# A change to a kernel

A Trainium2 kernel in raw Bass. Each change is traced through the code before it is run; then its result is given, and at the end why.

## The inputs

From the reference program:

~~~python
kernel_name = 'mk_adj_resnorm_d4_adj_512_6e130a'
~~~

The reference program's inputs, by name, type and shape:

~~~text
x: float32 [128, 64, 512]
adj: int32 [64, 64]
L0_gnn_W: float32 [512, 1024]
L0_gnn_b: float32 [512]
L1_gnn_W_heads: float32 [4, 512, 512]
L1_gnn_a_heads: float32 [4, 1024]
L1_gnn_W_out: float32 [2048, 512]
L1_gnn_a_out: float32 [1024]
L1_gnn_w1: float32 [512, 512]
L1_gnn_b1: float32 [512]
L1_gnn_w2: float32 [512, 512]
L1_gnn_b2: float32 [512]
L1_gnn_ln_gamma: float32 [512]
L1_gnn_ln_beta: float32 [512]
L2_gnn_W: float32 [512, 512]
L2_gnn_a_src: float32 [512]
L2_gnn_a_dst: float32 [512]
L3_gnn_W: float32 [512, 512]
L3_gnn_a_src: float32 [512]
L3_gnn_a_dst: float32 [512]
~~~

## The kernel

This version passes the check below. Parts that the changes do not touch are left out, as marked.

~~~python
from contextlib import ExitStack
import concourse.bass as bass
from concourse import mybir
F32 = mybir.dt.float32
F32R = mybir.dt.float32r
I32 = mybir.dt.int32
ALU = mybir.AluOpType
ACT = mybir.ActivationFunctionType
AX_X = mybir.AxisListType.X
P = 128
D = 512
KC = D // P
NODES = 64
HEADS = 4
# ... lines 15 to 19 left out
def ge(eng, sem, value):
    if not isinstance(value, int) or value > 0:
        eng.wait_ge(sem, value)
# ... lines 23 to 26 left out
def product(nc, out, lhs, rhs, chunks, first=True, last=True):
# ... lines 28 to 34 left out
class Attention:
    def __init__(self, nc, ctx, name, heads, slope, scores_psum, turned_psum, mask=None, f_parts=1):
        def sb(n, shape, dt=F32):
            return ctx.enter_context(nc.sbuf_tensor(f"{name}_{n}", shape, dt))
        def sem(n):
            return ctx.enter_context(nc.semaphore(f"{name}_{n}"))
# ... lines 41 to 56 left out
        self.f_ready, self.diag_ready, self.scores_done = sem("f_ready"), sem("diag_ready"), sem("scores_done")
# ... lines 58 to 64 left out
    def pool_diag(self, nc, pool, t, i64):
        pool.wait_ge(self.f_ready, self.f_parts * t + (self.f_parts + 1) // 2)
        ge(pool, self.scores_done, t)
        shape = [P, self.heads, NODES]
        nc.gpsimd.tensor_tensor(self.diag[:], i64[:, None, :].to_broadcast(shape),
                                self.f[:, 0:self.heads, None].to_broadcast(shape),
                                ALU.mult).then_inc(self.diag_ready, 1)
# ... lines 72 to 76 left out
    def dve_before_exp(self, nc, dve, t, fill):
        shape = [P, self.heads, NODES]
        dve.wait_ge(self.scores_done, t + 1)
        dve.wait_ge(self.f_ready, self.f_parts * (t + 1))
# ... lines 81 to 96 left out
        nc.vector.reduce_max(self.peak[:], self.e2[:], AX_X).then_inc(self.peaked, 1)
        dve.wait_ge(self.peaked, t + 1)
        nc.vector.tensor_tensor(self.e1[:], self.e2[:], self.peak[:, :, None].to_broadcast(shape),
                                ALU.subtract).then_inc(self.shifted, 1)
# ... lines 101 to 111 left out
    def dve_after_exp(self, nc, dve, t, gate=None):
        dve.wait_ge(self.exp_ready, t + 1)
        if self.heads > 1:
            nc.vector.reduce_sum(self.total[:], self.ex[:], AX_X).then_inc(self.totalled, 1)
# ... lines 116 to 118 left out
        if gate is not None:
            dve.wait_ge(self.inverted, t + 1)
            nc.vector.tensor_tensor(self.inv[:], self.inv[:], gate[:], ALU.mult).then_inc(self.gated, 1)
# ... lines 122 to 139 left out
    def act_turned(self, nc, act, t):
# ... lines 141 to 143 left out
        for g in range(2):
            r = slice(g * NODES, (g + 1) * NODES)
            nc.scalar.copy(self.turned[r, :, r], self.turned_psum[r, :, r]).then_inc(self.turned_ready, 1)
class Norm:
    def __init__(self, nc, ctx, name, shifted=False):
        def sb(n, shape):
            return ctx.enter_context(nc.sbuf_tensor(f"{name}_{n}", shape, F32))
        def sem(n):
            return ctx.enter_context(nc.semaphore(f"{name}_{n}"))
# ... lines 153 to 170 left out
    def pool_rstd(self, nc, pool, t, used, consts):
# ... lines 172 to 181 left out
        if self.shifted:
            pool.wait_ge(self.rstd_ready, t + 1)
            pool.wait_ge(self.less_ready, t + 1)
            nc.gpsimd.tensor_tensor(self.shift[:], self.less[:], self.rstd[:], ALU.mult
                                    ).then_inc(self.shift_ready, 1)
def gnn_stack_kernel(nc, x, adj, W0T, b0, Wh, ah, Wo, ao, w1, b1, w2, b2, gamma, beta,
                     W2, a2s, a2d, W3, a3s, a3d, out):
    B, N, _ = x.shape
    T = B * N // P
    x_rows = x.rearrange("b n d -> (b n) d")
    out_rows = out.rearrange("b n d -> (b n) d")
    x1_rows = nc.dram_tensor("x1_scratch", (B * N, D), F32).ap()
    att_rows = nc.dram_tensor("att_scratch", (T * P, D), F32).ap()
    def rows(dram, t):
        return dram[bass.ts(t, P), :]
    def chunked(w):
        return w.rearrange("(c p) n -> p c n", p=P)
    with ExitStack() as top:
        def sb(n, shape, dt=F32):
            return top.enter_context(nc.sbuf_tensor(n, shape, dt))
        def sem(n):
            return top.enter_context(nc.semaphore(n))
        NQ = 2 * HEADS * KC
        held = top.enter_context(ExitStack())
        ident = sb("ident", [P, P])
# ... lines 207 to 210 left out
        i64 = sb("i64", [P, NODES])
        norm_consts = sb("norm_consts", [P, 3])
        fill1 = sb("fill1", [P, 1])
# ... lines 214 to 219 stand in the diff
        stage_loaded = sem("stage_loaded")
        with ExitStack() as ctx:
            def sb(n, shape, dt=F32):
                return ctx.enter_context(nc.sbuf_tensor(n, shape, dt))
            def sem(n):
                return ctx.enter_context(nc.semaphore(n))
            XR, UN = 4, 4
# ... lines 227 to 237 stand in the diff
            xb = sb("xb", [P, D])
            wj = sb("wj", [P, D])
            z = sb("z", [P, D])
# ... lines 241 to 261 stand in the diff
            xT_done, xT_hi_ready, xT_lo_ready, wj_done, wj_ready, wi_done, nb_done = (
                sem("x0T_done"), sem("x0T_hi_ready"), sem("x0T_lo_ready"), sem("wj_done"), sem("wj_ready"),
# ... lines 264 to 269 left out
            block = ctx.enter_context(nc.Block())
# ... lines 271 to 273 left out
            def groups(eng, step):
# ... lines 275 to 281 left out
                    group(G, True)
                for G in range(HEADS + 2, T // GROUP):
# ... lines 284 to 299 stand in the diff
                    late = isinstance(G, int) and G >= HEADS
                    if q is not None and r == 0:
                        ge(sp, v_part, 2 * q)
                        for k in range(2):
                            a = ((a2d, a2s), (a3d, a3s))[G - HEADS][k] if late else ah[
                                bass.ds(G, 1), k * D:(k + 1) * D].rearrange("a o -> (a o)")
                            sp.dma_start(a_pair[:, k, :], a.partition_broadcast(P)).then_inc(pair_loaded, 16)
                    if q is not None and r % 2 == 0:
                        ge(sp, v_part, 2 * q)
                        source = (W2, W3)[G - HEADS][q % KC * P:(q % KC + 1) * P, :] if late else rows(Wh_rows, q)
                        sp.dma_start(v_stage[:], source).then_inc(v_loaded, 16)
                    sp.wait_ge(x1_ready, t + 1)
                    sp.dma_start(rows(x1_rows, t), x1[r % 2][:]).then_inc(x1_out[r % 2], 16)
                    if not isinstance(t, int) or t + XR < T:
                        sp.dma_start(xt[r % XR][:], rows(x_rows, t + XR)).then_inc(loaded[r % XR], 16)
                groups(sp, step)
                for b in range(2):
                    sp.wait_ge(x1_out[b], 16 * T // 2)
            @block.gpsimd
# ... lines 319 to 325 stand in the diff
                nc.gpsimd.memset(fill1[:], MASKED_L1).then_inc(consts_set, 1)
                nc.gpsimd.memset(ones[:], 1.0).then_inc(consts_set, 1)
                pool.wait_ge(zeros_set, 4)
                for g in range(2):
                    r = slice(g * NODES, (g + 1) * NODES)
                    pool.wait_ge(zeros_set, 4 + g)
                    nc.gpsimd.memset(same_graph[r, r], 1.0).then_inc(consts_set, 1)
                    pool.wait_ge(consts_set, 6 + g)
                    nc.gpsimd.affine_select(out=i64[:], in_=i64[:], compare_op=ALU.not_equal, fill=1.0,
                                            base=-g * NODES, pattern=[[-1, NODES]], channel_multiplier=1
                                            ).then_inc(zeros_set, 1)
                pool.wait_ge(zeros_set, 6)
# ... lines 338 to 344 stand in the diff
                def split_hi(q):
                    pool.wait_ge(stage_loaded, 16 * q + 16)
                    nc.gpsimd.tensor_copy(big_hi[:, bass.ds(q, 1), :], stage[:, None, :]
                                          ).then_inc(big_hi_ready, 1)
                def split_lo(q):
                    pool.wait_ge(big_hi_ready, q + 1)
                    nc.gpsimd.tensor_tensor(big_lo[:, bass.ds(q, 1), :], stage[:, None, :],
                                            big_hi[:, bass.ds(q, 1), :].bitcast(F32), ALU.subtract
                                            ).then_inc(big_lo_ready, 1)
                def tile(t, r):
                    pool.wait_ge(loaded[r], count(t, r))
                    ge(pool, own_ready, t)
                    nc.gpsimd.tensor_tensor(xb[:], xt[r][:], db[:], ALU.add).then_inc(xb_ready, 1)
# ... lines 358 to 373 left out
                    four(k, Wo, NQ // 2)
            @block.scalar
# ... lines 376 to 386 stand in the diff
                    nc.scalar.copy(xT[b][0][:], turn[b][:]).then_inc(xT_hi_ready, 1)
                def step(t, b, more=True):
# ... lines 389 to 392 left out
                    nc.scalar.copy(wj[:], wj_psum[:]).then_inc(wj_ready, 1)
                step(0, 0)
                step(1, 1)
                with act.Fori(1, T // 2 - 1) as g:
                    step(g * 2, 0)
                    step(g * 2 + 1, 1)
                step(T - 2, 0)
# ... lines 400 to 406 stand in the diff
                nc.vector.reduce_sum(deg[:], adj_f[:], AX_X).then_inc(setup_step, 1)
# ... lines 408 to 421 stand in the diff
                def x_lo(t, b):
                    dve.wait_ge(xT_hi_ready, t + 1)
                    nc.vector.tensor_tensor(xT[b][1][:], turn[b][:], xT[b][0][:].bitcast(F32), ALU.subtract
                                            ).then_inc(xT_lo_ready, 1)
# ... lines 426 to 436 stand in the diff
                        x_lo(t + 1, 1 - b)
                    dve.wait_ge(xb_ready, t + 1)
                    dve.wait_ge(wi_done, t + 1)
                    ge(dve, x1_ready, t)
                    nc.vector.scalar_tensor_tensor(z[:], wi_psum[b][:], deg[:], xb[:], ALU.mult, ALU.add
# ... lines 442 to 444 left out
                    nc.vector.tensor_tensor(z[:], nb_psum[b][:], z[:], ALU.add).then_inc(z_ready, 1)
# ... lines 446 to 448 left out
                    if q is not None and b == 1:
                        dve.wait_ge(pair_loaded, pairs(q, r))
                        dve.wait_ge(v_loaded, 16 * q + 16)
                        for k in range(2):
# ... lines 453 to 455 left out
                            nc.vector.tensor_tensor_reduce(
                                out=junk[:], in0=v_stage[:], in1=a_pair[:, k, :], scale=1.0, scalar=0.0,
                                op0=ALU.mult, op1=ALU.add,
# ... lines 459 to 464 left out
                    nc.vector.tensor_scalar(x1[b][:], z[:], norm.mv[:, 0:1], norm.rstd[:],
                                            ALU.subtract, ALU.mult).then_inc(x1_ready, 1)
# ... lines 467 to 470 left out
            def _(pe):
                def turn_x(t, r):
                    pe.wait_ge(loaded[r % XR], count(t, r % XR))
                    ge(pe, xT_lo_ready, t - 1)
                    for c in range(KC):
                        ins = nc.tensor.transpose(turn[r % 2][:, c, :], xt[r % XR][:, c * P:(c + 1) * P], ident[:])
                    ins.then_inc(xT_done, 1)
                def products(t, r):
# ... lines 479 to 482 left out
                    for part in range(2):
                        if isinstance(t, int) and t == 0:
                            pe.wait_ge(w0_lo_ready, part + 1)
                        chunks = [(c, KC + c) for c in range(2 * part, 2 * part + 2)]
                        ins = product(nc, wj_psum[:], xT[b], w0, chunks, first=part == 0, last=part == 1)
                    ins.then_inc(wj_done, 1)
                    ge(pe, own_ready, t - 1)
                    for part in range(2):
                        if isinstance(t, int) and t == 0:
                            pe.wait_ge(w0_lo_ready, part + 3)
                        chunks = [(c, c) for c in range(2 * part, 2 * part + 2)]
                        ins = product(nc, wi_psum[b][:], xT[b], w0, chunks, first=part == 0, last=part == 1)
                    ins.then_inc(wi_done, 1)
                    pe.wait_ge(wj_ready, t + 1)
                    ge(pe, z_ready, t - 1)
# ... lines 498 to 504 stand in the diff
                    turn_x(r + 1, r + 1)
                    products(r, r)
                with pe.Fori(1, T // UN - 1) as g:
# ... lines 508 to 514 left out
                for r in range(UN):
                    if r < UN - 1:
                        turn_x(T - UN + r + 1, r + 1)
                    products(T - UN + r, r)
        with ExitStack() as ctx:
            def sb(n, shape, dt=F32):
                return ctx.enter_context(nc.sbuf_tensor(n, shape, dt))
            def sem(n):
                return ctx.enter_context(nc.semaphore(n))
            def pb(n, shape):
                return ctx.enter_context(nc.psum_tensor(n, shape, F32))
# ... lines 526 to 532 left out
            attT = sb("attT", [P, D])
            junk = sb("junk", [P, D])
# ... lines 535 to 542 stand in the diff
            smallp = pb("smallp", [P, D])
            up = [pb(f"up{b}", [P, D]) for b in range(3)]
            U_HEAD, U_OUT = [0, 1, 2, 0], 1
            SO, SH, ST = NODES, P, 3 * P
            first_sem = sem("first_of_layer1")
            at = Attention(nc, ctx, "ah", HEADS, SLOPE_L1, smallp[:, SH:SH + HEADS * NODES], turn[:],
                           mask=mask1, f_parts=NV)
            ao_ = Attention(nc, ctx, "ao", 1, SLOPE_L1, smallp[:, SO:SO + NODES],
# ... lines 551 to 562 left out
            block = ctx.enter_context(nc.Block())
            def run(eng, step):
# ... lines 565 to 567 left out
                with eng.Fori(3, T - 1) as n:
                    step(n, True, True, True)
                step(T - 1, True, True, True)
                step(T, False, True, True)
                step(T + 1, False, False, True)
            @block.sync
            def _(sp):
                sp.dma_start(xin[:], rows(x1_rows, 0)).then_inc(xin_loaded, 16)
                sp.dma_start(ao_row[:], ao.partition_broadcast(P).rearrange("p (k o) -> p k o", o=D)
                             ).then_inc(a_loaded, 16)
                def store(t):
                    sp.wait_ge(att_ready, t + 1)
                    sp.dma_start(rows(att_rows, t), attT[:]).then_inc(att_stored, 16)
                def load(n):
                    multiplied = NV * n
                    sp.wait_ge(terms_ready, multiplied)
                    sp.wait_ge(xT_done, n)
                    sp.dma_start(xin[:], rows(x1_rows, n)).then_inc(xin_loaded, 16)
                for n in range(3):
                    load(n + 1)
# ... lines 588 to 594 stand in the diff
            def _(pool):
                nc.gpsimd.sem_clear(layer0_sems)
                at.pool_zero(nc)
                ao_.pool_zero(nc)
                def products_of(t, ks):
                    for k in ks:
# ... lines 601 to 603 left out
                        ge(pool, at.f_ready, NV * t + k - TR + 1)
                        nc.gpsimd.tensor_tensor(terms[:, k % TR, :], xin[:], v_row[:, k, :], ALU.mult
                                                ).then_inc(terms_ready, 1)
                def step(n, heads, sums, outs):
                    more = heads and not (isinstance(n, int) and n == T - 1)
                    if heads:
                        at.pool_diag(nc, pool, n, i64)
# ... lines 611 to 618 left out
                    if heads:
                        at.pool_prob(nc, pool, n)
                    if more:
                        products_of(n + 1, range(5, NV))
                products_of(0, range(NV))
                run(pool, step)
            @block.scalar
            def _(act):
                def x_hi(t):
                    act.wait_ge(xT_done, t + 1)
                    ge(act, wh_done, 4 * t)
                    nc.scalar.copy(xT[0][:], turn[:]).then_inc(xT_hi_ready, 1)
                def dots(t, ks):
                    for k in ks:
# ... lines 633 to 636 left out
                        act.wait_ge(terms_ready, NV * t + k + 1)
                        nc.scalar.activation(terms[:, k % TR, :], terms[:, k % TR, :], ACT.Identity,
                                             accum_out=at.f[:, k:k + 1]).then_inc(at.f_ready, 1)
                def head(n, h, heads, sums, between=None):
# ... lines 641 to 647 left out
                    if heads:
                        act.wait_ge(wh_done, 4 * n + h + 1)
                        ge(act, u_done, 4 * (n - 1) + h + 1)
                        nc.scalar.copy(wh[:, h, :], whp[h % 2][:]).then_inc(wh_ready, 1)
# ... lines 652 to 656 left out
                def step(n, heads, sums, outs):
                    more = heads and not (isinstance(n, int) and n == T - 1)
                    head(n, 0, heads, sums, between=lambda: dots(n, range(HEADS, NV)) if heads else None)
                    if outs:
# ... lines 661 to 663 left out
                        nc.scalar.copy(who[:], wop[:]).then_inc(who_ready, 1)
# ... lines 665 to 684 left out
                    if outs:
                        act.wait_ge(uo_done, n - 1)
                        ge(act, att_ready, n - 2)
                        act.wait_ge(ao_.f_ready, n - 1)
                        nc.scalar.activation(junk[:], up[U_OUT][:], ACT.Exp).then_inc(exo_ready, 1)
                x_hi(0)
                for k in range(NV):
                    act.wait_ge(v_spread, k + 1)
                    nc.scalar.copy(v_row[:, k, :], up[k % 2][:]).then_inc(v_ready, 1)
# ... lines 694 to 697 left out
            def _(dve):
                for k in range(NV):
                    h, half = k % HEADS, 1 - k // HEADS
                    ge(dve, v_spread, k - 1)
                    nc.vector.tensor_tensor(hv[k % 2][:].rearrange("p (c n) -> p c n", c=KC),
                                            ident[:, None, :].to_broadcast([P, KC, P]),
                                            v_cols[:, h * KC:(h + 1) * KC, half:half + 1]
                                            .to_broadcast([P, KC, P]), ALU.mult).then_inc(v_diag_ready, 1)
# ... lines 706 to 718 left out
                def low(k, h):
                    dve.wait_ge(hT_hi_ready, k + 1)
                    nc.vector.tensor_tensor(hT[h % 2][1][:].rearrange("p c n -> p (c n)"), hv[h % 2][:],
                                            hT[h % 2][0][:].bitcast(F32).rearrange("p c n -> p (c n)"),
                                            ALU.subtract).then_inc(hT_lo_ready, 1)
                def step(n, heads, sums, outs):
# ... lines 725 to 728 left out
                    if outs:
# ... lines 730 to 733 left out
                        nc.vector.tensor_tensor_reduce(
                            out=junk[:], in0=who[:], in1=ao_row[:, 0, :], scale=1.0, scalar=0.0,
                            op0=ALU.mult, op1=ALU.add, accum_out=ao_.f[:, 1:2]).then_inc(fo_part, 1)
                        dve.wait_ge(fo_part, n - 1)
                        nc.vector.tensor_tensor_reduce(
                            out=junk[:], in0=who[:], in1=ao_row[:, 1, :], scale=1.0, scalar=0.0,
                            op0=ALU.mult, op1=ALU.add, accum_out=ao_.f[:, 0:1]).then_inc(ao_.f_ready, 1)
# ... lines 741 to 770 left out
            def _(pe):
# ... lines 772 to 793 left out
                def out_part(k, h):
                    pe.wait_ge(hT_lo_ready, k + 1)
                    pe.wait_ge(hT_hi_ready, k + 1)
                    product(nc, wop[:], hT[h % 2], (big_hi, big_lo),
                            [(c, (HEADS + h) * KC + c) for c in range(KC)],
                            first=h == 0, last=h == HEADS - 1).then_inc(wo_done, 1)
                def step(n, heads, sums, outs):
# ... lines 801 to 804 left out
                    for h in range(HEADS):
                        if sums:
                            if h == 0:
                                pe.wait_ge(at.turned_ready, 2 * n)
# ... lines 809 to 830 left out
                    if heads:
                        if not (isinstance(n, int) and n == T - 1):
                            pe.wait_ge(xT_lo_ready, n + 2)
                        at.pe_turn(nc, pe, n, ident)
# ... lines 835 to 843 left out
                for k in range(NV):
# ... lines 845 to 854 left out
        with ExitStack() as ctx:
            def sb(n, shape, dt=F32):
                return ctx.enter_context(nc.sbuf_tensor(n, shape, dt))
            def sem(n):
                return ctx.enter_context(nc.semaphore(n))
            def pb(n, shape):
                return ctx.enter_context(nc.psum_tensor(n, shape, F32))
# ... lines 862 to 868 stand in the diff
            h1T = (sb("h1T_hi", [P, KC, P], F32R), sb("h1T_lo", [P, KC, P], F32R))
            x1 = [sb(f"x1r{b}", [P, D]) for b in range(2)]
# ... lines 871 to 884 left out
            n_y, n_1 = Norm(nc, ctx, "ny"), Norm(nc, ctx, "n1", shifted=True)
            class Gat:
                def __init__(self, name, q, base, tp):
                    self.q, self.turn = q, tp
                    self.att = Attention(nc, ctx, name, 1, SLOPE_L23, smallp[:, base:base + NODES],
                                         smallp[:, base + NODES:base + NODES + P]
                                         .rearrange("p (h n) -> p h n", h=1))
                    self.v_row = sb(name + "_v_row", [P, 2, D])
                    self.terms = sb(name + "_terms", [P, 2, D])
# ... lines 894 to 897 left out
                    self.norm = Norm(nc, ctx, name + "_n", shifted=True)
# ... lines 899 to 905 left out
                        sem(name + "_terms_ready"))
            g2 = Gat("g2", 2 * KC, 0, turn_2)
# ... lines 908 to 914 stand in the diff
                sem("att_hi_ready"), sem("att_lo_ready"), sem("h1_done"), sem("h1_ready"), sem("h1T_done"),
# ... lines 916 to 920 left out
            block = ctx.enter_context(nc.Block())
            def run(eng, step, ahead=0, behind=None):
                stop = T // R - (1 if ahead else 0)
# ... lines 924 to 931 left out
                for n in range(stop * R, T + 4):
                    step(n, n % R)
            def live(n, lag):
                return not isinstance(n, int) or 0 <= n - lag < T
            def pair(t, r):
# ... lines 937 to 949 stand in the diff
                    if live(n, 4):
                        sp.wait_ge(g3.x_ready, n - 3)
                        sp.dma_start(rows(out_rows, n - 4), res[:]).then_inc(res_stored, 16)
                    if live(n, 0) and live(n, -2):
                        sp.wait_ge(att_lo_ready, n + 1)
                        sp.wait_ge(att_turned, n + 1)
                        sp.dma_start(att[r % 2][:], rows(att_rows, n + 2)).then_inc(att_loaded[r % 2], 16)
                        sp.wait_ge(x1b_ready, n + 1)
                        sp.dma_start(x1[r % 2][:], rows(x1_rows, n + 2)).then_inc(x1_loaded[r % 2], 16)
                run(sp, step, ahead=2)
                sp.wait_ge(res_stored, 16 * T)
            @block.gpsimd
            def _(pool):
                g2.att.pool_zero(nc)
                g3.att.pool_zero(nc)
                def att_lo(t, r):
                    pool.wait_ge(att_hi_ready, t + 1)
                    nc.gpsimd.tensor_tensor(attS[r % 2][1][:].rearrange("p c n -> p (c n)"), att[r % 2][:],
                                            attS[r % 2][0][:].bitcast(F32).rearrange("p c n -> p (c n)"),
                                            ALU.subtract).then_inc(att_lo_ready, 1)
                def terms(g, t, k, x, ready):
# ... lines 971 to 973 left out
                    ge(pool, g.att.f_ready, 2 * t + k - 1)
                    nc.gpsimd.tensor_tensor(g.terms[:, k, :], x, g.v_row[:, k, :], ALU.mult
                                            ).then_inc(g.terms_ready, 1)
                def diag(g, t):
                    pool.wait_ge(g.att.f_ready, 2 * t + 1)
# ... lines 979 to 982 left out
                def step(n, r):
# ... lines 984 to 1008 left out
                    if live(n, 0):
                        if isinstance(n, int) and n == 0:
                            pool.wait_ge(rows_loaded, 64)
                        pool.wait_ge(x1_loaded[r % 2], pair(n, r))
# ... lines 1013 to 1018 left out
            def _(act):
                def att_hi(t, r):
                    act.wait_ge(att_loaded[r % 2], pair(t, r))
# ... lines 1022 to 1024 left out
                def x_hi(g, t):
                    act.wait_ge(g.xT_done, t + 1)
                    ge(act, g.wh_done, t)
                    nc.scalar.copy(g.xT[0][:], g.turn[:]).then_inc(g.xT_hi_ready, 1)
                def wh_out(g, t):
                    act.wait_ge(g.wh_done, t + 1)
                    ge(act, g.sums_done, t)
                    nc.scalar.copy(g.wh[:], bank_a[:]).then_inc(g.wh_ready, 1)
# ... lines 1033 to 1035 left out
                def dots(g, t):
                    ge(act, g.att.summed, t)
                    ge(act, g.att.diag_ready, t)
                    for k in range(2):
                        act.wait_ge(g.terms_ready, 2 * t + k + 1)
                        nc.scalar.activation(g.terms[:, k, :], g.terms[:, k, :], ACT.Identity,
                                             accum_out=g.att.f[:, k:k + 1]).then_inc(g.att.f_ready, 1)
# ... lines 1043 to 1046 left out
                def step(n, r):
# ... lines 1048 to 1078 left out
                        dots(g2, n - 1)
                    if live(n, 4):
# ... lines 1081 to 1105 stand in the diff
                            dve.wait_ge(g2.v_spread, s + 1)
                        first = (HEADS + k - 2) * KC
                        nc.vector.tensor_tensor(diag_v[s][:], ident[:, None, :].to_broadcast([P, KC, P]),
                                                v_cols[:, first:first + KC, s:s + 1]
                                                .to_broadcast([P, KC, P]), ALU.mult
                                                ).then_inc(g.diag_v_ready, 1)
                    weights_lo(k)
                def x_lo(g, t):
                    dve.wait_ge(g.xT_hi_ready, t + 1)
                    nc.vector.tensor_tensor(g.xT[1][:], g.turn[:], g.xT[0][:].bitcast(F32), ALU.subtract
                                            ).then_inc(g.xT_lo_ready, 1)
                def scores(g, t):
                    a = g.att
                    dve.wait_ge(a.scores_done, t + 1)
                    dve.wait_ge(a.f_ready, 2 * t + 2)
                    nc.vector.scalar_tensor_tensor(a.e1[:, 0, :], a.scores_psum, a.f[:, 1:2], bias23[:],
                                                   ALU.add, ALU.add).then_inc(a.summed, 1)
                def leaky(g, t):
# ... lines 1124 to 1126 left out
                    nc.vector.scalar_tensor_tensor(a.e2[:], a.e1[:], SLOPE_L23, a.e1[:], ALU.mult, ALU.max
                                                   ).then_inc(a.leaky, 1)
                def peak(g, t):
                    dve.wait_ge(g.att.leaky, t + 1)
                    nc.vector.tensor_reduce(g.att.peak[:], g.att.e2[:], AX_X, ALU.max, negate=True
# ... lines 1132 to 1139 left out
                def step(n, r):
# ... lines 1141 to 1156 left out
                    if live(n, 1):
                        dve.wait_ge(n_y.mv_ready, n)
                        nc.vector.scalar_tensor_tensor(y[:], y[:], n_y.mv[:, 0:1], gamma_row[:],
                                                       ALU.subtract, ALU.mult).then_inc(scaled, 1)
# ... lines 1161 to 1193 left out
                    if live(n, 0):
                        dve.wait_ge(h1T_hi_ready, n + 1)
                        nc.vector.scalar_tensor_tensor(h1T[1][:], turn_h[:], 0.0, h1T[0][:].bitcast(F32),
                                                       ALU.max, ALU.subtract).then_inc(h1T_lo_ready, 1)
# ... lines 1198 to 1211 left out
                dve.wait_ge(rows_loaded, 64)
                run(dve, step, behind=behind)
            @block.tensor
            def _(pe):
                def turn_x(g, t, x, ready):
                    pe.wait_ge(ready, t + 1)
                    ge(pe, g.xT_lo_ready, t)
                    for c in range(KC):
                        ins = nc.tensor.transpose(g.turn[:, c, :], x[:, c * P:(c + 1) * P], ident[:])
                    ins.then_inc(g.xT_done, 1)
# ... lines 1222 to 1228 stand in the diff
                    pe.wait_ge(g.att.diag_ready, t + 1)
                    nc.tensor.matmul(g.att.scores_psum, same_graph[:], g.att.diag[:, 0, :],
# ... lines 1231 to 1239 left out
                def step(n, r):
                    if live(n, 4):
                        if live(n, 3):
                            pe.wait_ge(g2.att.turned_ready, 2 * (n - 2))
                        g3.att.pe_turn(nc, pe, n - 4, ident)
# ... lines 1245 to 1252 left out
                    if live(n, 0):
                        pe.wait_ge(att_loaded[r % 2], pair(n, r))
                        ge(pe, h1T_lo_ready, n)
                        for c in range(KC):
                            ins = nc.tensor.transpose(turn_h[:, c, :], att[r % 2][:, c * P:(c + 1) * P], ident[:])
# ... lines 1258 to 1260 left out
                        product(nc, bank_b[:], attS[r % 2], (w_hi, w_lo), [(c, c) for c in range(KC)]
# ... lines 1262 to 1266 left out
                    if live(n, 0):
                        pe.wait_ge(h1_ready, n + 1)
                        pe.wait_ge(att_b2_ready, n + 1)
                        for c in range(KC):
                            ins = nc.tensor.transpose(turn_h[:, c, :], h1[:, c * P:(c + 1) * P], ident[:])
# ... lines 1272 to 1274 left out
                    if live(n, 3):
                        ge(pe, g2.wh_ready, capped(n - 1, T))
# ... lines 1277 to 1280 left out
                            pe.wait_ge(g3.att.turned_ready, 2 * (n - 3))
                        spread(g3, n - 3)
# ... lines 1283 to 1289 stand in the diff
                            pe.wait_ge(g3.att.summed, n - 2)
                        g2.att.pe_turn(nc, pe, n - 2, ident)
                    if live(n, 0):
                        product(nc, bank_b[:], h1T, (w_hi, w_lo), [(c, KC + c) for c in range(2, KC)], first=False
# ... lines 1294 to 1296 left out
                def behind(g, k):
                    for s in range(2):
                        pe.wait_ge(g.diag_v_ready, s + 1)
# ... lines 1300 to 1306 stand in the diff
        'L2_gnn_W', 'L2_gnn_a_src', 'L2_gnn_a_dst', 'L3_gnn_W', 'L3_gnn_a_src', 'L3_gnn_a_dst']
def kernel(**inputs):
# ... lines 1309 to 1314 left out
    for name in _INS:
        a = _np.asarray(inputs[name])
        if name == 'L0_gnn_W':
            a = a.T
# ... lines 1319 to 1326 left out
~~~

## The check

Each version is built for the chip and then run in the instruction-level simulator with its race detector on. The run must end, and the outputs must be finite and agree with the reference within bounds. A version can fail by a data race, a semaphore race, a deadlock, NaN or inf, wrong values, a read of memory that it has not written, or a refusal by the build. The simulator fills memory that was never written with NaN and refuses most reads of bytes that still belong to an earlier tile. The race detector takes semaphore waits and drains, with what follows from them, as order. Queue order serves between TensorE's matmuls and transposes, except in the row-tile case below; on another engine it does not order a compute instruction's write after an earlier compute instruction's read, whatever the distance. It also counts as data races, when nothing orders them, two engines on one PSUM bank and 32-partition quadrant, reads included; two matmuls from different row tiles of one tiling mode into one bank and quadrant; and two Pool instructions in which different Q7 cores both read or both write the same 16 partitions, the cores being counted from each operand's start partition. A wait on an engine's compute instruction covers its earlier compute instructions. Most reads of SBUF or PSUM bytes last written under another tensor's name are refused, padding included.

## Change 1, to the kernel above

~~~diff
--- before.py
+++ after.py
@@ -214,6 +214,8 @@
         mask1 = sb("mask1", [P, NODES], I32)
         bias23 = sb("bias23", [P, NODES])
         gate = sb("gate", [P, 1])
+        w_first = sb("w_first", [P, KC, D])
+        w_first_loaded = sem("w_first_loaded")
         big_hi = held.enter_context(nc.sbuf_tensor("big_hi", [P, NQ, D], F32R))
         big_lo = held.enter_context(nc.sbuf_tensor("big_lo", [P, NQ, D], F32R))
         att_stored = sem("att_stored")
@@ -227,11 +229,10 @@
             GROUP = 2 * KC
             WP = 2
             w0 = (sb("w0_hi", [P, 2 * KC, D], F32R), sb("w0_lo", [P, 2 * KC, D], F32R))
-            w0f = sb("w0f", [P, WP, D])
+            w0f = [w_first[:, b * WP:(b + 1) * WP, :] for b in range(KC // WP)]
             stage = sb("stage", [P, D])
             v_stage = sb("v_stage", [P, D])
             a_pair = sb("a_pair", [P, 2, D])
-            junk = sb("junk0", [P, D])
             v_sums = sb("v_sums", [P, KC, 2])
             xt = [sb(f"xt{r}", [P, D]) for r in range(XR)]
             xT = [(sb(f"x0T_hi{b}", [P, KC, P], F32R), sb(f"x0T_lo{b}", [P, KC, P], F32R)) for b in range(2)]
@@ -241,21 +242,22 @@
             x1 = [sb(f"x1_{b}", [P, D]) for b in range(2)]
             adj_i = sb("adj_i", [P, NODES], I32)
             adj_f = sb("adj_f", [P, NODES])
-            zero_f = sb("zero_f", [P, NODES])
+            adj_bd, zero_f = z[:, 0:P], z[:, P:P + NODES]
             none = sb("none", [P, 1])
             deg = sb("deg", [P, 1])
-            adj_bd = sb("adj_bd", [P, P])
             adj_T = sb("adj_T", [P, P])
             db = sb("db", [P, D])
             turn = [ctx.enter_context(nc.psum_tensor(f"turn0{b}", [P, KC, P], F32)) for b in range(2)]
             wj_psum = ctx.enter_context(nc.psum_tensor("wj_psum", [P, D], F32))
             wi_psum = [ctx.enter_context(nc.psum_tensor(f"wi_psum{b}", [P, D], F32)) for b in range(2)]
             nb_psum = [ctx.enter_context(nc.psum_tensor(f"nb_psum{b}", [P, D], F32)) for b in range(2)]
+            junk = ctx.enter_context(nc.psum_tensor("junk0", [P, D], F32))
             first_sem = sem("first_of_layer0")
             norm = Norm(nc, ctx, "n0")
             loaded = [sem(f"loaded{r}") for r in range(XR)]
-            small_loaded, w0_loaded, w0_hi_ready, w0_lo_ready = (
-                sem("small_loaded"), sem("w0_loaded"), sem("w0_hi_ready"), sem("w0_lo_ready"))
+            w0_loaded = [sem(f"w0_loaded{b}") for b in range(2)]
+            small_loaded, b0_loaded, w0_hi_ready, w0_lo_ready = (
+                sem("small_loaded"), sem("b0_loaded"), sem("w0_hi_ready"), sem("w0_lo_ready"))
             zeros_set, consts_set, adj_ready, setup_step, bd_ready, bd_turned, adj_T_ready = (
                 sem("zeros_set"), sem("consts_set"), sem("adj_ready"), sem("setup_step"), sem("bd_ready"),
                 sem("bd_turned"), sem("adj_T_ready"))
@@ -284,16 +286,16 @@
                     group(G, False)
             @block.sync
             def _(sp):
+                sp.dma_start(xt[0][:], rows(x_rows, 0)).then_inc(loaded[0], 16)
                 for g in range(2):
                     sp.dma_start(adj_i[g * NODES:(g + 1) * NODES, :], adj).then_inc(small_loaded, 16)
-                sp.dma_start(db[:], b0.partition_broadcast(P)).then_inc(small_loaded, 16)
-                sp.dma_start(xt[0][:], rows(x_rows, 0)).then_inc(loaded[0], 16)
                 for k in range(2 * KC // WP):
                     piece = (k * WP + KC) % (2 * KC) * P
-                    ge(sp, w0_lo_ready, k)
-                    sp.dma_start(w0f[:], W0T[piece:piece + WP * P, :].rearrange("(c p) n -> p c n", p=P)
-                                 ).then_inc(w0_loaded, 16)
-                    if k == 0:
+                    ge(sp, w0_lo_ready, k - 1)
+                    sp.dma_start(w0f[k % 2], W0T[piece:piece + WP * P, :].rearrange("(c p) n -> p c n", p=P)
+                                 ).then_inc(w0_loaded[k % 2], 16)
+                    if k == 1:
+                        sp.dma_start(db[:], b0.partition_broadcast(P)).then_inc(b0_loaded, 16)
                         for r in range(1, XR):
                             sp.dma_start(xt[r][:], rows(x_rows, r)).then_inc(loaded[r], 16)
                 def step(t, r, q, G):
@@ -319,7 +321,7 @@
             def _(pool):
                 nc.gpsimd.memset(ident[:], 0.0).then_inc(zeros_set, 1)
                 nc.gpsimd.memset(i64[:], 0.0).then_inc(zeros_set, 1)
-                nc.gpsimd.memset(adj_bd[:], 0.0).then_inc(zeros_set, 1)
+                nc.gpsimd.memset(adj_bd, 0.0).then_inc(zeros_set, 1)
                 nc.gpsimd.memset(same_graph[:], 0.0).then_inc(zeros_set, 1)
                 for k, value in enumerate((LN_EPS, -0.5, -1.0)):
                     nc.gpsimd.memset(norm_consts[:, k:k + 1], value).then_inc(consts_set, 1)
@@ -338,7 +340,7 @@
                 nc.gpsimd.affine_select(out=ident[:], in_=ident[:], compare_op=ALU.not_equal, fill=1.0,
                                         base=0, pattern=[[-1, P]], channel_multiplier=1).then_inc(consts_set, 1)
                 pool.wait_ge(consts_set, 8)
-                pool.wait_ge(setup_step, 6)
+                pool.wait_ge(setup_step, 7)
                 def load_block(q, source, k):
                     ge(pool, big_lo_ready, q)
                     pool.dma_start(stage[:], source[bass.ts(k, P), :]).then_inc(stage_loaded, 16)
@@ -376,11 +378,11 @@
             def _(act):
                 for k in range(2 * KC // WP):
                     first = (k * WP + KC) % (2 * KC)
-                    act.wait_ge(w0_loaded, 16 * (k + 1))
-                    nc.scalar.copy(w0[0][:, first:first + WP, :], w0f[:]).then_inc(w0_hi_ready, 1)
                     if k == 0:
                         act.wait_ge(xT_done, 1)
                         nc.scalar.copy(xT[0][0][:], turn[0][:]).then_inc(xT_hi_ready, 1)
+                    act.wait_ge(w0_loaded[k % 2], 16 * (k // 2 + 1))
+                    nc.scalar.copy(w0[0][:, first:first + WP, :], w0f[k % 2]).then_inc(w0_hi_ready, 1)
                 def x_hi(t, b):
                     act.wait_ge(xT_done, t + 1)
                     ge(act, wi_done, t - 1)
@@ -400,7 +402,7 @@
                 step(T - 1, 1, False)
             @block.vector
             def _(dve):
-                dve.wait_ge(small_loaded, 48)
+                dve.wait_ge(small_loaded, 32)
                 dve.wait_ge(zeros_set, 6)
                 nc.vector.tensor_copy(adj_f[:], adj_i[:]).then_inc(adj_ready, 1)
                 dve.wait_ge(adj_ready, 1)
@@ -408,14 +410,13 @@
                 nc.vector.tensor_scalar(mask1[:], adj_f[:], 0.0, None, ALU.is_le).then_inc(setup_step, 1)
                 nc.vector.tensor_scalar(bias23[:], adj_f[:], 0.0, MASKED_L23, ALU.is_equal, ALU.mult
                                         ).then_inc(setup_step, 1)
-                nc.vector.tensor_scalar(zero_f[:], adj_f[:], 0.0, None, ALU.is_equal).then_inc(setup_step, 1)
+                nc.vector.tensor_scalar(zero_f, adj_f[:], 0.0, None, ALU.is_equal).then_inc(setup_step, 1)
                 for g in range(2):
                     r = slice(g * NODES, (g + 1) * NODES)
                     nc.vector.tensor_copy(adj_bd[r, r], adj_f[r, :]).then_inc(bd_ready, 1)
                 dve.wait_ge(setup_step, 4)
-                nc.vector.tensor_reduce(none[:], zero_f[:], AX_X, ALU.min).then_inc(setup_step, 1)
-                nc.vector.tensor_scalar(db[:], db[:], deg[:], None, ALU.mult).then_inc(setup_step, 1)
-                dve.wait_ge(setup_step, 6)
+                nc.vector.tensor_reduce(none[:], zero_f, AX_X, ALU.min).then_inc(setup_step, 1)
+                dve.wait_ge(setup_step, 5)
                 nc.vector.tensor_scalar(gate[:], none[:], -1.0, 1.0, ALU.mult, ALU.add).then_inc(setup_step, 1)
                 dve.wait_ge(bd_turned, 1)
                 nc.vector.tensor_copy(adj_T[:], nb_psum[1][:, 0:P]).then_inc(adj_T_ready, 1)
@@ -426,11 +427,14 @@
                 for k in range(2 * KC // WP):
                     first = (k * WP + KC) % (2 * KC)
                     dve.wait_ge(w0_hi_ready, k + 1)
-                    nc.vector.tensor_tensor(w0[1][:, first:first + WP, :], w0f[:],
+                    nc.vector.tensor_tensor(w0[1][:, first:first + WP, :], w0f[k % 2],
                                             w0[0][:, first:first + WP, :].bitcast(F32),
                                             ALU.subtract).then_inc(w0_lo_ready, 1)
                     if k == 0:
                         x_lo(0, 0)
+                    if k == 1:
+                        dve.wait_ge(b0_loaded, 16)
+                        nc.vector.tensor_scalar(db[:], db[:], deg[:], None, ALU.mult).then_inc(setup_step, 1)
                 def step(t, r, q, G):
                     b = r % 2
                     if not isinstance(t, int) or t + 1 < T:
@@ -498,7 +502,7 @@
                     nc.tensor.matmul(nb_psum[b][:], adj_T[:], wj[:], start=True, stop=True).then_inc(nb_done, 1)
                 pe.wait_ge(consts_set, 8)
                 pe.wait_ge(bd_ready, 2)
-                nc.tensor.transpose(nb_psum[1][:, 0:P], adj_bd[:], ident[:]).then_inc(bd_turned, 1)
+                nc.tensor.transpose(nb_psum[1][:, 0:P], adj_bd, ident[:]).then_inc(bd_turned, 1)
                 turn_x(0, 0)
                 pe.wait_ge(adj_T_ready, 1)
                 for r in range(UN):
@@ -535,8 +539,8 @@
             ao_row = sb("ao_row", [P, 2, D])
             NV = 2 * HEADS
             v_row = sb("v_row", [P, NV, D])
-            TR = 4
-            terms = sb("terms", [P, TR, D])
+            TR = KC
+            terms = w_first
             whp = [pb(f"whp{b}", [P, D]) for b in range(2)]
             wop = pb("wop", [P, D])
             turn = pb("turn", [P, HEADS, P])
@@ -588,7 +592,10 @@
                 with sp.Fori(3, T - 1) as n:
                     load(n + 1)
                     store(n - 3)
-                for t in range(T - 4, T):
+                store(T - 4)
+                sp.wait_ge(at.f_ready, NV * T)
+                sp.dma_start(w_first[:], chunked(w1)).then_inc(w_first_loaded, 16)
+                for t in range(T - 3, T):
                     store(t)
                 sp.wait_ge(att_stored, 16 * T)
             @block.gpsimd
@@ -862,7 +869,7 @@
             R = 4
             w_hi = sb("w_hi", [P, 4 * KC, D], F32R)
             w_lo = sb("w_lo", [P, 4 * KC, D], F32R)
-            stage = [sb(f"stage{b}", [P, KC, D]) for b in range(2)]
+            stage = [w_first, sb("w_second", [P, KC, D])]
             att = [sb(f"att{b}", [P, D]) for b in range(2)]
             attS = [(sb(f"att_hi{b}", [P, KC, P], F32R), sb(f"att_lo{b}", [P, KC, P], F32R)) for b in range(2)]
             h1 = sb("h1", [P, D])
@@ -908,7 +915,7 @@
             g3 = Gat("g3", 3 * KC, 2 * P, turn_3)
             weights = (w1, w2, W2, W3)
             w_loaded = [sem(f"w_loaded{b}") for b in range(2)]
-            w_hi_ready, w_lo_ready, rows_loaded = sem("w_hi_ready"), sem("w_lo_ready"), sem("rows_loaded")
+            w_hi_parts, w_lo_parts, rows_loaded = sem("w_hi_parts"), sem("w_lo_parts"), sem("rows_loaded")
             att_loaded = [sem(f"att_loaded{b}") for b in range(2)]
             x1_loaded = [sem(f"x1_loaded{b}") for b in range(2)]
             att_hi_ready, att_lo_ready, h1_done, h1_ready, h1T_done, h1T_hi_ready, h1T_lo_ready = (
@@ -937,13 +944,15 @@
                 return 16 * (t // 2 + 1) if isinstance(t, int) else 8 * (t - r % 2) + 16
             @block.sync
             def _(sp):
+                sp.dma_start(att[0][:], rows(att_rows, 0)).then_inc(att_loaded[0], 16)
                 for k, w in enumerate(weights):
-                    ge(sp, w_lo_ready, k - 1)
-                    sp.dma_start(stage[k % 2][:], chunked(w)).then_inc(w_loaded[k % 2], 16)
+                    ge(sp, w_lo_parts, KC * (k - 1))
+                    if k > 0:
+                        sp.dma_start(stage[k % 2][:], chunked(w)).then_inc(w_loaded[k % 2], 16)
                     if k == 1:
-                        for b in range(2):
-                            sp.dma_start(att[b][:], rows(att_rows, b)).then_inc(att_loaded[b], 16)
-                            sp.dma_start(x1[b][:], rows(x1_rows, b)).then_inc(x1_loaded[b], 16)
+                        sp.dma_start(x1[0][:], rows(x1_rows, 0)).then_inc(x1_loaded[0], 16)
+                        sp.dma_start(att[1][:], rows(att_rows, 1)).then_inc(att_loaded[1], 16)
+                        sp.dma_start(x1[1][:], rows(x1_rows, 1)).then_inc(x1_loaded[1], 16)
                         for row, src in ((b1_row, b1), (b2_row, b2), (gamma_row, gamma), (beta_row, beta)):
                             sp.dma_start(row[:], src.partition_broadcast(P)).then_inc(rows_loaded, 16)
                 def step(n, r):
@@ -1081,25 +1090,29 @@
                         ge(act, res_stored, 16 * (n - 4))
                         normalise(g3.norm, n - 4, g3.z[:], res[:], g3.x_ready)
                 def weights_hi(k):
-                    act.wait_ge(w_loaded[k % 2], 16 * (k // 2 + 1))
-                    nc.scalar.copy(w_hi[:, k * KC:(k + 1) * KC, :], stage[k % 2][:]
-                                   ).then_inc(w_hi_ready, 1)
+                    if k == 0:
+                        act.wait_ge(w_first_loaded, 16)
+                    else:
+                        act.wait_ge(w_loaded[k % 2], 16 * ((k + 1) // 2))
+                    for c in range(KC):
+                        nc.scalar.copy(w_hi[:, k * KC + c, :], stage[k % 2][:, c, :]).then_inc(w_hi_parts, 1)
                 def behind(g, k):
                     weights_hi(k)
                     for s in range(2):
                         act.wait_ge(g.v_spread, s + 1)
                         nc.scalar.copy(g.v_row[:, s, :], g.sums[:]).then_inc(g.v_ready, 1)
+                weights_hi(0)
                 att_hi(0, 0)
-                weights_hi(0)
                 weights_hi(1)
                 run(act, step, ahead=1, behind=behind)
             @block.vector
             def _(dve):
                 def weights_lo(k):
-                    dve.wait_ge(w_hi_ready, k + 1)
-                    nc.vector.tensor_tensor(w_lo[:, k * KC:(k + 1) * KC, :], stage[k % 2][:],
-                                            w_hi[:, k * KC:(k + 1) * KC, :].bitcast(F32),
-                                            ALU.subtract).then_inc(w_lo_ready, 1)
+                    for c in range(KC):
+                        dve.wait_ge(w_hi_parts, k * KC + c + 1)
+                        nc.vector.tensor_tensor(w_lo[:, k * KC + c, :], stage[k % 2][:, c, :],
+                                                w_hi[:, k * KC + c, :].bitcast(F32), ALU.subtract
+                                                ).then_inc(w_lo_parts, 1)
                 def behind(g, k):
                     for s in range(2):
                         if k == 3:
@@ -1222,7 +1235,7 @@
                 def project(g, t):
                     pe.wait_ge(g.xT_lo_ready, t + 1)
                     if isinstance(t, int) and t == 0:
-                        pe.wait_ge(w_lo_ready, g.q // KC + 1)
+                        pe.wait_ge(w_lo_parts, g.q + KC)
                     product(nc, bank_a[:], g.xT, (w_hi, w_lo),
                             [(c, g.q + c) for c in range(KC)]).then_inc(g.wh_done, 1)
                 def spread(g, t):
@@ -1283,7 +1296,7 @@
                     if live(n, 0):
                         pe.wait_ge(h1T_lo_ready, n + 1)
                         if isinstance(n, int) and n == 0:
-                            pe.wait_ge(w_lo_ready, 2)
+                            pe.wait_ge(w_lo_parts, 2 * KC)
                         product(nc, bank_b[:], h1T, (w_hi, w_lo), [(c, KC + c) for c in range(2)], last=False)
                     if live(n, 2):
                         if live(n, 3):
@@ -1300,7 +1313,7 @@
                         ge(pe, g.v_ready, s)
                         nc.tensor.matmul(g.sums[:], ones[:], diag_v[s][:].rearrange("p c n -> p (c n)"),
                                          start=True, stop=True).then_inc(g.v_spread, 1)
-                pe.wait_ge(w_lo_ready, 1)
+                pe.wait_ge(w_lo_parts, KC)
                 run(pe, step, behind=behind)
 _INS = ['x', 'adj', 'L0_gnn_W', 'L0_gnn_b', 'L1_gnn_W_heads', 'L1_gnn_a_heads', 'L1_gnn_W_out', 'L1_gnn_a_out',
         'L1_gnn_w1', 'L1_gnn_b1', 'L1_gnn_w2', 'L1_gnn_b2', 'L1_gnn_ln_gamma', 'L1_gnn_ln_beta',
~~~

### Trace

1. Hunks in order.
- Top: `w_first` [P,4,512] F32 (8192 bytes a partition) and semaphore `w_first_loaded`, both before `big_hi`.
- Layer 0 buffers: `w0f` becomes two views of `w_first`; SBUF `junk0` goes; `adj_bd` and `zero_f` become views of `z`; `junk` becomes a PSUM tensor.
- Layer 0 semaphores: `w0_loaded` becomes two, `b0_loaded` is new.
- Layer 0 SP: `xt[0]` first, double-buffered W0 pieces, `db` at k=1.
- Pool: memset operand; wait on `setup_step` 6 becomes 7.
- ACT: xT copy ahead of the W0 copy; new waits.
- DVE: `small_loaded` 32; `db` scaling moved to k=1; PE transpose reads `adj_bd`.
- Layer 1: `terms = w_first`, TR = 4; SP preloads w1 after `store(T - 4)`.
- Layer 2: `stage[0]` is `w_first`; counts per chunk in `w_hi_parts` and `w_lo_parts`; reordered loads; ACT runs `weights_hi(0)` first.

2. Does layer 0 fit in SBUF? The Trainium skill's SBUF page gives about 208 KiB usable, 212992 bytes. Visible top tensors: big pair 131072, `w_first` 8192, ident 512, i64 256, mask1 256, bias23 256, and 20 bytes for norm_consts, fill1 and gate. From their uses, same_graph and ones take 512 each and v_cols about 192. Sum 141780.
Layer 0: w0 32768, stage 2048, v_stage 2048, a_pair 4096, v_sums 32, xt 8192, xT 8192, xb, wj and z 6144, x1 4096, adj_i and adj_f 512, none and deg 8, adj_T 512, db 2048. Sum 70696. Norm tensors are small, about 64. Total about 212540, a few hundred bytes below the limit. Rounding the dozen tiny tensors to 32 bytes would add roughly 230. Lines 207-210 are left out, so this is not proved, but the visible sum fits.
Growth is 8192 - 4096 - 2048 - 256 - 512 = 1280. Layers 1 and 2 trade an 8192-byte tensor for `w_first`, so neither grows.

3. PSUM in layer 0: turn 2, wj 1, wi 2, nb 2, junk 1, which is 8 banks exactly. Layer 1 already takes whp 2, wop, turn, smallp and up 3, which is 8, so no bank is held at top level. `junk` is written only by DVE `tensor_tensor_reduce`, fp32 out, with both inputs in SBUF. The PSUM page permits a 4-byte VectorE write, and no other engine has that bank. Legal.

4. `z` aliases. Pool memsets `adj_bd` (zeros_set), DVE waits `zeros_set, 6`, copies two diagonal blocks (bd_ready 2), PE waits 2 and transposes to bd_turned. Could DVE's first `z` write overtake the PE read? `dve.wait_ge(bd_turned, 1)` precedes it. `zero_f` is columns 128..191, disjoint from `adj_bd`. Its reduce increments setup_step to 5, and `dve.wait_ge(setup_step, 5)` stands before any step. The bytes carry the name `z` throughout. Both reads are closed before reuse.

5. setup_step now counts deg 1, mask1 2, bias23 3, zero_f 4, none 5, gate 6, db 7. All are DVE increments. `dve.wait_ge(setup_step, 4)` and `5` each follow exactly that many. The Pool's 7 includes db, which its `xt + db` add reads. DVE waits `b0_loaded, 16` before scaling; deg was covered by the wait on 5.
Can the Pool's later wait make a cycle? DVE reaches k=1 through x_lo(0,0), which needs xT_hi_ready 1, hence PE's transpose with consts_set 8; the Pool issued that increment before this wait. ACT's early xT_done wait needs only loaded[0], bd_ready and ident. SP issues db at k=1 with no wait, since `ge(sp, w0_lo_ready, 0)` is empty. No cycle.

6. W0 pieces, four trips. SP k=0,1 run free into halves 0 and 1; k=2 waits w0_lo_ready 1; k=3 waits 2. ACT waits w0_loaded[0] 16, [1] 16, [0] 32, [1] 32. DVE's subtraction k follows hi copy k, so lo count k-1 proves both readers of half k%2 done. At most one DMA is in flight per semaphore, so a partial count cannot be mixed. Pieces start at chunks 4, 6, 0, 2, matching PE's wj part waits 1, 2 and wi waits 3, 4.

7. Layer 1 `terms`: the same [P,4,512] shape as before. Pool writes slot k%4, ACT reads and rewrites it, then increments at.f_ready. Could the w1 DMA land on a live slot? SP waits `at.f_ready, NV * T`, which is 8T, the last of ACT's eight dots for each of T tiles. Each dot follows its Pool product through terms_ready. Nothing touches `terms` afterwards. Ordered.

8. Does that wait block stores that the dots need? The SP loop's last trip n=T-2 does load(T-1) and store(T-5); then store(T-4). The remaining dots of tile T-1 come in ACT's step T-1, in `head(n, 0, ..., between=...)`, before that step's outs. Steps through T-2 output tiles up to T-4, which can reuse attT once T-5 is stored. Tile T-3, output in step T-1, needs at most T-4 stored. Only tile T-2, in step T, needs store(T-3), and step T supplies no dots. The Pool's last products are issued at the end of step T-2, whose output work concerns tile T-4. No cycle appears; some wait lines of attT's writer are left out, but any wait it needs is for the preceding store.

9. Crossing into layer 2: nothing in layer 1 waits on the w1 DMA's own semaphore. `act.wait_ge(w_first_loaded, 16)` guards its first read, and the semaphore is allocated ahead of first_sem, outside the layer's own group. Only `w_first` is written, and it stays allocated. att_rows were complete by `att_stored, 16 * T` before att[0] is loaded.

10. Layer 2 weights. SP: k=0 skipped; k=1 to stage[1]; k=2 waits w_lo_parts 4, stage[0]; k=3 waits 8, stage[1]. ACT: k=1 waits w_loaded[1] at 16*(2//2)=16; k=2 waits w_loaded[0] at 16*(3//2)=16; k=3 waits w_loaded[1] at 32. All equal the increments. DVE waits 4k+c+1 for each chunk. PE: start 4, h1 product 8, g2 project 8+4=12, g3 12+4=16. Each count equals whole blocks finished. stage[0] refills after four lo parts, each of which follows its hi copy, so both readers are done.

11. ACT's new order, `weights_hi(0)` then `att_hi(0, 0)`, depends only on w_first_loaded and att_loaded[0], both issued already. SP's k=3 wait needs weights_hi(1), fed by the k=1 load. No loop forms.

12. Forecast: the riskiest access is the w1 prefetch into `w_first` while it serves as `terms`; `sp.wait_ge(at.f_ready, NV * T)` closes it, and store(T-4) ahead of it prevents the hang. The remaining doubt is the few hundred bytes of SBUF left in layer 0, with a few allocations unprinted. The printed lines point to a pass.

Verdict before the run: it passes the check (chance of passing: 82 in 100).

### Result

The version passed the check.

## Why change 1 passed

A near version failed with a semaphore race:

~~~text
SemaphoreRace: DVE (I-766) waits for semaphore $114 small_loaded >= 32, which can be met by SP (I-53) (incremented it to 16), SP (I-54) (incremented it to 32) and also by SP (I-54) (incremented it to 32), SP (I-57) (incremented it to 48): on hardware the wait may pass after either.
~~~

From that version to this one:

~~~diff
--- before.py
+++ after.py
@@ -257,5 +257,6 @@
             loaded = [sem(f"loaded{r}") for r in range(XR)]
             w0_loaded = [sem(f"w0_loaded{b}") for b in range(2)]
-            small_loaded, w0_hi_ready, w0_lo_ready = sem("small_loaded"), sem("w0_hi_ready"), sem("w0_lo_ready")
+            small_loaded, b0_loaded, w0_hi_ready, w0_lo_ready = (
+                sem("small_loaded"), sem("b0_loaded"), sem("w0_hi_ready"), sem("w0_lo_ready"))
             zeros_set, consts_set, adj_ready, setup_step, bd_ready, bd_turned, adj_T_ready = (
                 sem("zeros_set"), sem("consts_set"), sem("adj_ready"), sem("setup_step"), sem("bd_ready"),
@@ -295,5 +296,5 @@
                                  ).then_inc(w0_loaded[k % 2], 16)
                     if k == 1:
-                        sp.dma_start(db[:], b0.partition_broadcast(P)).then_inc(small_loaded, 16)
+                        sp.dma_start(db[:], b0.partition_broadcast(P)).then_inc(b0_loaded, 16)
                         for r in range(1, XR):
                             sp.dma_start(xt[r][:], rows(x_rows, r)).then_inc(loaded[r], 16)
@@ -433,5 +434,5 @@
                         x_lo(0, 0)
                     if k == 1:
-                        dve.wait_ge(small_loaded, 48)
+                        dve.wait_ge(b0_loaded, 16)
                         nc.vector.tensor_scalar(db[:], db[:], deg[:], None, ALU.mult).then_inc(setup_step, 1)
                 def step(t, r, q, G):
~~~

The place most easily broken is DVE's first wait, lowered from `dve.wait_ge(small_loaded, 48)` to `dve.wait_ge(small_loaded, 32)`. In the near version the `db` load still did `.then_inc(small_loaded, 16)`. SP issues it at k=1 with nothing ahead to hold it: `ge(sp, w0_lo_ready, k - 1)` is empty at k=0 and k=1.

The message names that wait (I-766): 32 can be met by I-53 with I-54, or by I-54 with I-57, which raises the count to 48. I-57 is likely the `db` load. DVE could then read `adj_i` before both halves had landed.

The passing version sends `db` to `b0_loaded`, with `dve.wait_ge(b0_loaded, 16)` before the scaling. Only the two `adj_i` loads now raise `small_loaded`, so 32 is their full total. The kernel before the change was safe because 48 was the sum of all three loads.

The message gives the checker's rule. The Trainium skill's DMA page agrees: with two DMAs in flight on one semaphore, the later one's engine completions can fill an earlier count. Harm on a chip is possible for the near version; not run.

The `w_first` prefetch is ordered by `sp.wait_ge(at.f_ready, NV * T)`.

The trace in hindsight. Step 5 comes nearest to the deciding point: it finds that `db` is issued at k=1 without a wait and that DVE waits `b0_loaded, 16`. It does not ask who can raise `small_loaded`; step 1 merely lists the 32, and no later step tests it. That the two adjacency loads alone make 2 × 16 = 32 goes unsaid.

Step 6 does apply the shared-semaphore argument to `w0_loaded`. The w1 prefetch, named riskiest in step 12, is closed by the right line.

The pass settles the doubt in step 2 about the few hundred bytes left, which rest on a total (about 212540) resting partly on tensors in left-out lines, and the doubt in step 8, where attT's writer is left out.

To carry over. When a DMA is moved later and a wait on its shared semaphore is lowered, check that each DMA beyond those the wait counts raises that semaphore in an order after the wait or after the increments that the wait counts; otherwise give the moved DMA its own semaphore.
